# A change to a kernel

A Trainium2 kernel in raw Bass. Each change is traced through the code before it is run; then its result is given, and at the end why.

## The inputs

From the reference program:

~~~python
kernel_name = 'mk_adaln_ffn_d1_seqx_r8_3a8685'
~~~

The reference program's inputs, by name, type and shape:

~~~text
x: float32 [32, 32, 512]
itok_B_0_23: int32 [32]
L0_cond_W: float32 [512, 512]
L0_cond_b: float32 [512]
L0_cond_lora_As: float32 [32, 512, 16]
L0_cond_lora_Bs: float32 [32, 16, 512]
L0_ffn_router_w: float32 [512, 16]
L0_ffn_router_b: float32 [16]
L0_ffn_router_bias: float32 [16]
L0_ffn_ew1: float32 [16, 512, 128]
L0_ffn_eb1: float32 [16, 128]
L0_ffn_ew2: float32 [16, 512, 128]
L0_ffn_eb2: float32 [16, 128]
L0_ffn_ew3: float32 [16, 128, 512]
L0_ffn_eb3: float32 [16, 512]
L0_ffn_sw1: float32 [512, 256]
L0_ffn_sb1: float32 [256]
L0_ffn_sw2: float32 [512, 256]
L0_ffn_sb2: float32 [256]
L0_ffn_sw3: float32 [256, 512]
L0_ffn_sb3: float32 [512]
~~~

## The kernel

This version passes the check below. Parts that the changes do not touch are left out, as marked.

~~~python
from contextlib import ExitStack
import concourse.bass as bass
from concourse import mybir
F32 = mybir.dt.float32
F32R = mybir.dt.float32r
I32 = mybir.dt.int32
U32 = mybir.dt.uint32
BF16 = mybir.dt.bfloat16
ALU = mybir.AluOpType
ACT = mybir.ActivationFunctionType
AX = mybir.AxisListType
P = 128
SEQS, SEQ_LEN, DIM = 32, 32, 512
T = SEQS * SEQ_LEN
TILES = T // P
KC = DIM // P
SLOTS, RANK = 32, 16
LORA_SCALE = 32 / RANK
SEQ_PER_GROUP = P // RANK
COLS, QUARTER = 32, P // 32
GROUPS_L = SEQS * RANK // P
GT = T // GROUPS_L
E, INTER, SHARED = 16, 128, 256
GROUPS, PER_GROUP, LIM, K = 4, 4, 2, 2
PAIRS = 4
TOP = 8
BLOCKS = (K * T + E * (P - 1)) // P
FULL = K * T // P
BPAD = 32
W12 = KC * 2 * INTER
IC = SHARED // P
HALF = T // 2
XCHUNKS = GROUPS_L + 1
WARM_UP = 16
LOW_ON_PE = (5, 6, 7)
STACK = 96
BIG = 3.0e38
UNROLL = 4
AHEAD = UNROLL + 2
XT_RING = 4
EXPERTS_PER_LOAD = 4
ARENA_KIB = 180
LOOP_END = BLOCKS - BLOCKS % UNROLL
DRAINED = BLOCKS - LOOP_END
Y_RING = UNROLL
LOOP_AT, LEFT_AT, LOW_AT = range(BPAD, BPAD + 3)
STORED_AT, LOW_STORED_AT = BPAD + 4, BPAD + 4 + Y_RING
LOW_BLOCKS = (K * T - T) // P
# ... lines 49 to 52 left out
def program(nc, x, xT, seq_slot, condWT, cond_b, lora, router_w, router_b, router_bias,
            w12, b12, w3, b3s, sw12, sb12, sw3, out):
    xt_rows = nc.dram_tensor("xt_rows", (T, DIM), F32, kind="Internal").ap()
    y_rows = nc.dram_tensor("y_rows", (K * T + BLOCKS * P, DIM), F32, kind="Internal").ap()
    with ExitStack() as ctx:
        def sb(name, shape, dt=F32):
            return ctx.enter_context(nc.sbuf_tensor(name, shape, dt))
        def sem(name):
            return ctx.enter_context(nc.semaphore(name))
        bank = [ctx.enter_context(nc.psum_tensor(f"bank{i}", [P, 512], F32)) for i in range(8)]
        rw_raw = sb("rw_raw", [P, KC, E])
        rw_split = sb("rw_split", [P, KC, 2, E], F32R)
# ... lines 65 to 77 left out
        def at(kib, name, shape, dt=F32):
            return nc.alloc_sbuf_tensor_at(name, shape, dt, offset=arena_at + kib * 1024)
# ... lines 80 to 90 left out
        w3_sb = at(64, "w3_sb", [P, E * DIM])
        xtT_split = [(at(96, "xtT_h0", [P, KC, HALF], F32R), at(104, "xtT_l0", [P, KC, HALF], F32R)),
                     (at(112, "xtT_h1", [P, KC, HALF], F32R), at(120, "xtT_l1", [P, KC, HALF], F32R))]
        b12_sb = at(96, "b12_sb", [P, E * 2 * INTER])
        x_sb = at(112, "x_sb", [P, TILES, DIM])
        sw12_split = at(128, "sw12_h", [P, 2, KC, SHARED], F32R), at(136, "sw12_l", [P, 2, KC, SHARED], F32R)
        xgT_sb = at(128, "xgT_sb", [P, 2, KC, P])
        y_ring = at(132, "y_ring01", [P, 2, DIM]), at(176, "y_ring23", [P, 2, DIM])
        pre_sb = at(136, "pre_sb", [P, 2, 2 * INTER])
        gl_sb = at(138, "gl_sb", [P, 2, INTER])
        h_sb = at(139, "h_sb", [P, 2, INTER])
        hT_sb = at(140, "hT_sb", [P, 2, P])
        sw3_raw = at(144, "sw3_raw", [P, IC, DIM])
        sw3_split = at(148, "sw3_h", [P, IC, DIM], F32R), at(144, "sw3_l", [P, IC, DIM], F32R)
        xt_ring = at(148, "xt_ring01", [P, 2, DIM]), at(176, "xt_ring23", [P, 2, DIM])
        lora_raw = at(152, "lora_raw", [P, 2, 2 * DIM])
        loraA_sb = at(160, "loraA_sb", [P, 2, KC, P])
        loraB_split = at(168, "loraB_h", [P, 2, DIM], F32R), at(172, "loraB_l", [P, 2, DIM], F32R)
        onehot_off = at(152, "onehot_off", [P, K * TILES, P], F32R)
        hsT_sb = at(160, "hsT_sb", [P, IC, T])
        hsT_split = at(152, "hsT_h", [P, IC, T], F32R), at(160, "hsT_l", [P, IC, T], F32R)
        blk_tok = at(168, "blk_tok", [P, K * TILES, BPAD], F32R)
        blk_hit = at(172, "blk_hit", [P, K * TILES, BPAD])
        selpos = at(170, "selpos", [P, K, TILES, E])
        xg_sb = at(168, "xg_sb", [P, 4, DIM])
        sg_sb = at(176, "sg_sb", [P, 2, HALF])
        ident = sb("ident", [P, P])
        ones = sb("ones", [P, P])
        upper_b = sb("upper_b", [P, P], BF16)
        ones_b = sb("ones_b", [P, P], BF16)
        lmask = sb("lmask", [P, SEQ_PER_GROUP, SEQ_LEN])
        tri16 = sb("tri16", [P, E, E])
        cols_i = sb("cols_i", [P, P], I32)
        cols = sb("cols", [P, BPAD])
        part_i = sb("part_i", [P, 1], I32)
        part16_i = sb("part16_i", [P, 1], I32)
        part16 = sb("part16", [P, 1])
        slot_no_i = sb("slot_no_i", [P, BPAD], I32)
        both = sb("both", [2 * E, E])
        slot_i = sb("slot_i", [P, GROUPS_L], I32)
        slot_f = sb("slot_f", [P, GROUPS_L])
        slot_f2 = sb("slot_f2", [P, GROUPS_L])
        lora_row = sb("lora_row", [P, GROUPS_L], I32)
        lgT = sb("lgT", [2 * E, 2 * P])
        rb_col = sb("rb_col", [2 * E, 1])
        lgs = sb("lgs", [P, TILES, E])
        ex = sb("ex", [P, TILES, E])
        sc = sb("sc", [P, TILES, E])
        sc1 = sb("sc1", [P, TILES, E])
        best = sb("best", [P, TILES, TOP])
        best_at = sb("best_at", [P, TILES, TOP], U32)
        pick = sb("pick", [P, TILES, K], U32)
        val = sb("val", [P, K, TILES])
        tmp = sb("tmp", [P, TILES, E])
        red = sb("red", [P, TILES])
        red2 = sb("red2", [P, TILES])
# ... lines 147 to 152 left out
        base = sb("base", [P, E])
# ... lines 154 to 178 left out
        slot_no = sb("slot_no", [P, BPAD])
        seq_in, small_in, x_in, b12_in, sw3_in = (
            sem("seq_in"), sem("small_in"), sem("x_in"), sem("b12_in"), sem("sw3_in"))
        condW_in = [sem(f"condW_in{k}") for k in range(KC)]
        xT_in = [sem(f"xT_in{c}") for c in range(XCHUNKS)]
        sw12_in, experts_in = sem("sw12_in"), sem("experts_in")
        lora_in = [sem(f"lora_in{g}") for g in range(GROUPS_L)]
        condW_hi, condW_done, rw_hi, rw_done = sem("condW_hi"), sem("condW_done"), sem("rw_hi"), sem("rw_done")
        xT_hi, xT_done, sw12_hi, sw12_done = sem("xT_hi"), sem("xT_done"), sem("sw12_hi"), sem("sw12_done")
        loraA_copied, loraB_hi, loraB_done = (
            sem("loraA_copied"), sem("loraB_hi"), sem("loraB_done"))
        lhT_hi, lhT_done, xtT_hi, xtT_done = sem("lhT_hi"), sem("lhT_done"), sem("xtT_hi"), sem("xtT_done")
        pool_step, consts_ready = sem("pool_step"), sem("consts_ready")
        lora_row_ready = sem("lora_row_ready")
        loraA_turned, lh_done, lh_masked = sem("loraA_turned"), sem("lh_done"), sem("lh_masked")
        cond_done, xt_ready, xt_turned = sem("cond_done"), sem("xt_ready"), sem("xt_turned")
        xt_stored = [sem(f"xt_stored{s}") for s in range(XT_RING)]
        lgT_done, lgT_copied = sem("lgT_done"), sem("lgT_copied")
        logits_done, shifted, exp_done, dve_step = sem("logits_done"), sem("shifted"), sem("exp_done"), sem("dve_step")
        chosen_ready, counts_done, ranks_done, onehots_ready, slots_done = (
            sem("chosen_ready"), sem("counts_done"), sem("ranks_done"), sem("onehots_ready"), sem("slots_done"))
        hs_hi, hs_done, sw3_hi, sw3_done = sem("hs_hi"), sem("hs_done"), sem("sw3_hi"), sem("sw3_done")
        b3s_in, b3s_hi, b3s_done, gate_ones = sem("b3s_in"), sem("b3s_hi"), sem("b3s_done"), sem("gate_ones")
        ahead_read, low_known, low_stored = sem("ahead_read"), sem("low_known"), sem("low_stored")
# ... lines 203 to 218 left out
        def xT_place(g):
            return xT_raw2 if g == 2 else xT_raw[:, g % 3]
        def xt_place(i):
            return xt_ring[i % XT_RING // 2][:, i % 2, :]
        def y_place(s):
            return y_ring[s % Y_RING // 2][:, s % 2, :]
        def stored(eng, at, least):
            return [eng.value_load(eid[0:1, at + s:at + s + 1], min_val=16 * least // Y_RING,
                                   max_val=16 * -(-BLOCKS // Y_RING)) for s in range(Y_RING)]
        def cond_bank(i):
            return bank[(0, 1, 7)[i % 3]]
        def hidden_bank(u, m):
            return bank[((7, 0), (2, 3), (1, 5), (7, 6))[u][m]]
        def shared_bank(i):
            return bank[(7, 0, 1, 2, 3, 4, 5, 6)[i]]
        def low_tiles(first, i, n=1):
            return low_sb[:, bass.ds(first + i * DIM, n * DIM)]
        def low_at(eng):
            return eng.value_load(eid[0:1, LOW_AT:LOW_AT + 1], min_val=0, max_val=UPPER_W12)
        def last_group(eng):
            return eng.value_load(eid[0:1, LOOP_AT:LOOP_AT + 1], min_val=FULL - UNROLL, max_val=LOOP_END - UNROLL)
        def blocks_left(eng):
            return eng.value_load(eid[0:1, LEFT_AT:LEFT_AT + 1], min_val=0, max_val=DRAINED)
        def each_group(eng, first, top, group):
            with eng.Fori(first, FULL, UNROLL) as b:
                group(b)
            with eng.If(top >= FULL):
                with eng.Fori(FULL, LOOP_END, UNROLL) as b:
                    with eng.If(b < top + UNROLL):
                        group(b)
        def drained(eng, left, drain):
            for n in range(1, DRAINED + 1):
                with eng.If(left == n):
                    drain(n)
        def load_experts(eng, first, last, w_sb, w):
            n, width = min(EXPERTS_PER_LOAD, last - first), w.shape[-1]
            for e in range(first, last, n):
                eng.dma_start(w_sb[:, e * width:(e + n) * width].rearrange("p (e c) -> p e c", e=n),
                              w[e:e + n].rearrange("e p c -> p e c")).then_inc(experts_in, 16)
        def xT_chunk(c):
            return (0, slice(c, c + 1)) if c < 2 else (c - 1, slice(0, 2))
        block = ctx.enter_context(nc.Block())
        @block.sync
        def _(sp):
            sp.dma_start(slot_i[:], seq_slot).then_inc(seq_in, 16)
            def load_xT(c):
                g, tiles = xT_chunk(c)
                if c == 4:
                    sp.wait_ge(xT_done, 2)
                    sp.wait_ge(lh_done, 1)
                sp.dma_start(xT_place(g)[:, tiles],
                             xT.rearrange("(g i) p k t -> g p i k t", i=2)[g][:, tiles]).then_inc(xT_in[c], 16)
# ... lines 271 to 274 left out
            sp.dma_start(condb_sb[:], cond_b.partition_broadcast(P)).then_inc(small_in, 16)
            sp.dma_start(rw_raw[:], router_w).then_inc(small_in, 16)
            sp.dma_start(rb_col[:], router_b).then_inc(small_in, 16)
            sp.dma_start(rbias_sb[:], router_bias.partition_broadcast(P)).then_inc(small_in, 16)
            sp.dma_start(sb12_sb[:], sb12).then_inc(small_in, 16)
            sp.dma_start(b3s_raw[:], b3s).then_inc(b3s_in, 16)
            load_xT(3)
            sp.wait_ge(condW_done, KC)
            sp.dma_start(sw12_raw[:], sw12).then_inc(sw12_in, 16)
            sp.dma_start(sw3_raw[:], sw3).then_inc(sw3_in, 16)
            load_xT(4)
            for i in range(TILES):
                sp.wait_ge(xt_ready, i + 1)
                sp.dma_start(xt_rows[i * P:(i + 1) * P, :], xt_place(i)).then_inc(xt_stored[i % XT_RING], 16)
                if i % 2 == 1:
                    sp.wait_ge(cond_done, i + 1)
                    load_experts(sp, E // 2 + i - 1, E // 2 + i + 1, w12_sb, w12)
            sp.wait_ge(sw12_done, 2)
            sp.wait_ge(xT_done, XCHUNKS)
            load_experts(sp, 0, E, w3_sb, w3)
            sp.wait_ge(sh_up_done, IC)
            sp.dma_start(b12_sb[:], b12.partition_broadcast(P)).then_inc(b12_in, 16)
            sp.wait_ge(sh_up_done, 2 * IC)
            for i in range(TILES):
                sp.wait_ge(y_copied, UNROLL + i)
                sp.dma_start(x_sb[:, i, :], x[i * P:(i + 1) * P, :]).then_inc(x_in, 16)
            by_tile = y_rows[0:K * T, :].rearrange("(k i p) d -> k p i d", k=K, p=P)
            sp.wait_ge(low_known, 1)
            first = low_at(sp)
            low_counts = stored(sp, LOW_STORED_AT, LOW_BLOCKS)
            counts = stored(sp, STORED_AT, FULL)
# ... lines 306 to 322 left out
        @block.gpsimd
        def _(pool):
            pool.iota(part_i[:], pattern=[[0, 1]], base=0, channel_multiplier=1).then_inc(consts_ready, 1)
            pool.iota(cols_i[:], pattern=[[1, P]], base=0, channel_multiplier=0).then_inc(consts_ready, 1)
            pool.iota(slot_no_i[:], pattern=[[P, BPAD]], base=0, channel_multiplier=1).then_inc(consts_ready, 1)
            pool.memset(ident[:], 0.0).then_inc(pool_step, 1)
            pool.memset(lmask[:], LORA_SCALE).then_inc(pool_step, 1)
            pool.memset(ones[:], 1.0).then_inc(pool_step, 1)
            pool.memset(tri16[:], 1.0).then_inc(pool_step, 1)
            pool.memset(both[:], 0.0).then_inc(pool_step, 1)
            pool.wait_ge(pool_step, 5)
            pool.affine_select(out=ident[:], in_=ident[:], compare_op=ALU.not_equal, fill=1.0, base=0,
                               pattern=[[-1, P]], channel_multiplier=1).then_inc(consts_ready, 1)
            pool.affine_select(out=lmask[:], in_=lmask[:], compare_op=ALU.is_ge, fill=0.0, base=0,
                               pattern=[[-RANK, SEQ_PER_GROUP], [0, SEQ_LEN]],
                               channel_multiplier=1).then_inc(pool_step, 1)
            pool.wait_ge(pool_step, 6)
            pool.affine_select(out=lmask[:], in_=lmask[:], compare_op=ALU.is_ge, fill=0.0, base=RANK - 1,
                               pattern=[[RANK, SEQ_PER_GROUP], [0, SEQ_LEN]],
                               channel_multiplier=-1).then_inc(pool_step, 1)
            pool.wait_ge(pool_step, 7)
            pool.tensor_tensor(lmask[:, 0:QUARTER], lmask[:, 0:QUARTER], lmask[:, QUARTER:], ALU.add).then_inc(consts_ready, 1)
            def gather_lora(g):
                if g >= 2:
                    pool.wait_ge(loraA_turned, g - 1)
                    pool.wait_ge(loraB_done, g - 1)
                pool.indirect_dma_start(lora_raw[:, g % 2, :], None, lora,
                                        bass.IndirectOffsetOnAxis(ap=lora_row[:, g:g + 1], axis=0)).then_inc(lora_in[g], 16)
            pool.wait_ge(lora_row_ready, 1)
            gather_lora(0)
            gather_lora(1)
            for e in (0, E):
                pool.affine_select(out=both[:], in_=both[:], compare_op=ALU.not_equal, fill=1.0, base=-e,
                                   pattern=[[-1, E]], channel_multiplier=1).then_inc(pool_step, 1)
                pool.wait_ge(pool_step, 8 + e // E)
            pool.affine_select(out=upper_b[:], in_=ones[:], compare_op=ALU.is_gt, fill=0.0, base=0,
                               pattern=[[1, P]], channel_multiplier=-1).then_inc(consts_ready, 1)
            pool.tensor_copy(ones_b[:], ones[:]).then_inc(consts_ready, 1)
            pool.affine_select(out=tri16[:], in_=tri16[:], compare_op=ALU.is_gt, fill=0.0, base=0,
                               pattern=[[1, E], [-1, E]], channel_multiplier=0).then_inc(consts_ready, 1)
            gather_lora(2)
            gather_lora(3)
            pool.wait_ge(logits_done, PAIRS)
            pool.memset(gate[:], 0.0).then_inc(pool_step, 1)
            pool.wait_ge(pool_step, 10)
            pool.memset(gate[:, :, E:E + 1], 1.0).then_inc(gate_ones, 1)
            pool.memset(gate[:, :, 32 + E:32 + E + 1], 1.0).then_inc(gate_ones, 1)
            by_block = [P, K * TILES, BPAD]
            pool.wait_ge(blk_hit_ready, 1)
            pool.tensor_tensor(blk_tok[:], blk_hit[:], pair_row[:].unsqueeze(2).to_broadcast(by_block), ALU.mult
                               ).then_inc(blk_tok_ready, 1)
            pool.wait_ge(slot_tok_ready, 1)
            for s in range(XT_RING):
                pool.wait_ge(xt_stored[s], 16 * TILES // XT_RING)
            def gather(b):
                if b >= 4:
                    pool.wait_ge(xg_turned, b - 3)
                pool.indirect_dma_start(xg_sb[:, b % 4, :], None, xt_rows,
                                        bass.IndirectOffsetOnAxis(ap=slot_tok[:, b:b + 1], axis=0)
                                        ).then_inc(gathered[b % 4], 16)
            def scatter(b):
                pool.wait_ge(y_copied, b + 1)
                pool.indirect_dma_start(y_rows, bass.IndirectOffsetOnAxis(ap=slot_row[:, b:b + 1], axis=0),
                                        y_place(b), None).then_inc(y_scattered[b % Y_RING], 16)
            def group(g):
                for b in range(g * UNROLL, (g + 1) * UNROLL):
                    if b + AHEAD < BPAD:
                        gather(b + AHEAD)
                    scatter(b)
# ... lines 392 to 409 left out
        def _(act):
            def hi_xT(c):
                g, tiles = xT_chunk(c)
                act.wait_ge(xT_in[c], 16)
                act.copy(xT_split[g][0][:, tiles], xT_place(g)[:, tiles]).then_inc(xT_hi, 1)
            def hi_condW(k):
                act.wait_ge(condW_in[k], 16)
                act.copy(condW_split[0][:, k, :], condW_raw[:, k, :]).then_inc(condW_hi, 1)
            def hi_lora(g):
                act.wait_ge(loraA_turned, g + 1)
                if g >= 2:
                    act.wait_ge(lh_done, g - 1)
                act.copy(loraA_sb[:, g % 2], bank[5][:].rearrange("p (k r) -> p k r", k=KC)).then_inc(loraA_copied, 1)
                if g >= 2:
                    act.wait_ge(cond_done, 2 * g - 2)
                act.copy(loraB_split[0][:, g % 2], lora_raw[:, g % 2, DIM:2 * DIM]).then_inc(loraB_hi, 1)
            def hi_lhT(g):
                act.wait_ge(lh_masked, g + 1)
                if g >= 1:
                    act.wait_ge(cond_done, 2 * g)
                act.copy(lhT_split[0][:, 0:P], lhT_sb[:, 0:P]).then_inc(lhT_hi, 1)
            def hi_xtT(i):
                act.wait_ge(xt_turned, i + 1)
                n, t = i * P // HALF, i * P % HALF
                act.copy(xtT_split[n][0][:, :, t:t + P],
                         bank[2 + i % 2][:].rearrange("p (k t) -> p k t", k=KC)).then_inc(xtT_hi, 1)
            def exps(q):
                tiles = slice(2 * q, 2 * q + 2)
                act.wait_ge(shifted, q + 1)
                act.activation(ex[:, tiles], lgs[:, tiles], ACT.Exp).then_inc(exp_done, 1)
            def copy_lgT(q):
                act.wait_ge(lgT_done, q + 1)
                act.activation(lgT[:], bank[6][0:2 * E, 0:2 * P], ACT.Identity, bias=rb_col[:, 0:1]).then_inc(lgT_copied, 1)
            for k in (0, 1, 3):
                act.dma_start(condW_raw[:, k, :], condWT[k]).then_inc(condW_in[k], 16)
            hi_condW(0)
            hi_xT(0)
            for k in range(1, KC):
                hi_condW(k)
            hi_xT(1)
            hi_xT(2)
            hi_lora(0)
            hi_lhT(0)
            for i in range(TILES):
# ... lines 454 to 467 left out
                if i in (3, 4):
                    if i == 3:
                        act.wait_ge(sw12_in, 16)
                    act.copy(sw12_split[0][:, i - 3], sw12_raw[:, i - 3]).then_inc(sw12_hi, 1)
            copy_lgT(PAIRS - 1)
            exps(PAIRS - 1)
            for s in range(2, XT_RING):
                act.wait_ge(xt_stored[s], 16 * TILES // XT_RING)
            def gate_silu(u):
                act.wait_ge(sh_gate_done, u + 1)
                if u >= 2:
                    act.wait_ge(sh_hidden, u - 1)
                act.activation(sg_sb[:, u % 2, :], hidden_bank(u, 0)[:], ACT.Silu,
                               bias=sb12_sb[:, 0, u % IC:u % IC + 1]).then_inc(sh_silu, 1)
            def hi_hs(u):
                act.wait_ge(sh_hidden, u + 1)
                n, c = u // IC, u % IC
                act.copy(hsT_split[0][:, c, n * HALF:(n + 1) * HALF], hsT_sb[:, c, n * HALF:(n + 1) * HALF]).then_inc(hs_hi, 1)
            for u in range(3):
                gate_silu(u)
            act.wait_ge(slots_done, 1)
            hi_hs(0)
            hi_hs(1)
            for s in range(2):
                act.wait_ge(xt_stored[s], 16 * TILES // XT_RING)
            act.wait_ge(sw3_in, 16)
            act.copy(sw3_split[0][:], sw3_raw[:]).then_inc(sw3_hi, 1)
            hi_hs(2)
            act.wait_ge(b3s_in, 16)
            act.copy(b3s_split[:], b3s_raw[:]).then_inc(b3s_hi, 1)
            gate_silu(3)
            def copy_xgT(b, s):
                act.wait_ge(xg_turned, b + 1)
                act.copy(xgT_sb[:, s % 2], bank[s % 2][:].rearrange("p (k t) -> p k t", k=KC)).then_inc(xgT_copied, 1)
            def silu(b, s):
                act.wait_ge(pre_ready, b + 1)
                act.activation(gl_sb[:, s % 2, :], pre_sb[:, s % 2, 0:INTER], ACT.Silu).then_inc(act_ready, 1)
            def copy_hT(b, s):
                act.wait_ge(h_turned, b + 1)
                act.copy(hT_sb[:, s % 2, :], bank[4][:, 0:P]).then_inc(hT_copied, 1)
            def steps(b, s):
                copy_hT(b, s)
                copy_xgT(b + 2, s + 2)
                silu(b + 1, s + 1)
            act.wait_ge(sh_up_done, 2 * IC)
            copy_xgT(0, 0)
            copy_xgT(1, 1)
            for n in range(2):
                act.wait_ge(gateT_done, n + 1)
                act.copy(gateT[:, n * 512:(n + 1) * 512], bank[4 + n][0:STACK, :]).then_inc(gateT_copied, 1)
            silu(0, 0)
            hi_hs(3)
            act.wait_ge(eid_ready, 1)
            top = last_group(act)
            left = blocks_left(act)
            def group(b):
                for s in range(UNROLL):
                    steps(b + s, s)
            def drain(n):
                for s in range(n):
                    copy_hT(top + (UNROLL + s), s)
                    if s + 2 < n:
                        copy_xgT(top + (UNROLL + s + 2), s + 2)
                    if s + 1 < n:
                        silu(top + (UNROLL + s + 1), s + 1)
# ... lines 533 to 537 left out
        def _(dve):
            made = [0]
            def then(ins):
                made[0] += 1
                ins.then_inc(dve_step, 1)
                dve.wait_ge(dve_step, made[0])
            def over_tiles(ap, n=TILES):
                return ap.unsqueeze(1).to_broadcast([P, n, E])
            def over_experts(ap, n=TILES):
                return ap.unsqueeze(2).to_broadcast([P, n, E])
# ... lines 548 to 552 left out
            then(dve.tensor_scalar(slot_f2[:], slot_f[:], float(RANK), None, ALU.mult))
            dve.tensor_scalar(lora_row[:], slot_f2[:], part16[:, 0:1], None, ALU.add).then_inc(lora_row_ready, 1)
            then(dve.tensor_copy(cols[:], cols_i[:, 0:BPAD]))
            then(dve.tensor_copy(slot_no[:], slot_no_i[:]))
            then(dve.tensor_scalar(pair_row[:], slot_no[:, 0:K * TILES], float(-K * T), None, ALU.add))
            def rest(lo, whole, hi, made_sem):
                dve.tensor_tensor(lo, whole, hi.bitcast(F32), ALU.subtract).then_inc(made_sem, 1)
            def lo_condW(k):
                dve.wait_ge(condW_hi, k + 1)
                rest(condW_split[1][:, k, :], condW_raw[:, k, :], condW_split[0][:, k, :], condW_done)
            def lo_xT(c):
                g, tiles = xT_chunk(c)
                hi, lo = xT_split[g]
                dve.wait_ge(xT_hi, c + 1)
                rest(lo[:, tiles], xT_place(g)[:, tiles], hi[:, tiles], xT_done)
            def lo_lora(g):
                dve.wait_ge(loraB_hi, g + 1)
                rest(loraB_split[1][:, g % 2], lora_raw[:, g % 2, DIM:2 * DIM], loraB_split[0][:, g % 2], loraB_done)
            def mask_lh(g):
                dve.wait_ge(lh_done, g + 1)
                halves = "p (h t) -> p h t"
                dve.tensor_tensor(lhT_sb[:, 0:P].rearrange(halves, h=2),
                                  bank[4][:, 0:P // 2].unsqueeze(1).to_broadcast([P, 2, P // 2]),
                                  lmask[:, 0:QUARTER].rearrange("p q r -> p (q r)").rearrange(halves, h=2), ALU.mult
                                  ).then_inc(lh_masked, 1)
                dve.wait_ge(lhT_hi, g + 1)
                rest(lhT_split[1][:, 0:P], lhT_sb[:, 0:P], lhT_split[0][:, 0:P], lhT_done)
            def lo_xtT(i):
                dve.wait_ge(xtT_hi, i + 1)
                n, t = i * P // HALF, i * P % HALF
                rest(xtT_split[n][1][:, :, t:t + P], bank[2 + i % 2][:].rearrange("p (k t) -> p k t", k=KC),
                     xtT_split[n][0][:, :, t:t + P], xtT_done)
            lg = bank[6][:, 2 * P:3 * P].rearrange("p (i e) -> p i e", e=E)
            def shift_logits(q):
                tiles = slice(2 * q, 2 * q + 2)
                dve.wait_ge(logits_done, q + 1)
                then(dve.tensor_reduce(red[:, tiles], lg[:, tiles], AX.X, ALU.max))
                dve.tensor_tensor(lgs[:, tiles], lg[:, tiles], over_experts(red[:, tiles], 2), ALU.subtract).then_inc(shifted, 1)
            def choose(q):
                tiles = slice(2 * q, 2 * q + 2)
                dve.wait_ge(exp_done, q + 1)
                then(dve.tensor_reduce(red[:, tiles], ex[:, tiles], AX.X, ALU.add))
                then(dve.reciprocal(red2[:, tiles], red[:, tiles]))
                then(dve.tensor_tensor(tmp[:, tiles], ex[:, tiles], over_experts(red2[:, tiles], 2), ALU.mult))
                then(dve.tensor_tensor(sc[:, tiles], tmp[:, tiles], over_tiles(rbias_sb[:], 2), ALU.add))
                for i in range(2 * q, 2 * q + 2):
# ... lines 599 to 608 left out
                then(dve.tensor_tensor(sel[:, :, tiles], pick[:, tiles].rearrange("p i k -> p k i").unsqueeze(3).to_broadcast(by_pick),
                                       cols_i[:, 0:E].unsqueeze(1).unsqueeze(1).to_broadcast(by_pick), ALU.is_equal))
                dve.tensor_tensor(chosen[:, tiles], sel[:, 0, tiles], sel[:, 1, tiles], ALU.add).then_inc(chosen_ready, 1)
            lo_condW(0)
            lo_xT(0)
            for k in range(1, KC):
                lo_condW(k)
            lo_xT(1)
            lo_xT(2)
            lo_lora(0)
            dve.wait_ge(consts_ready, 5)
            mask_lh(0)
            dve.wait_ge(small_in, 16 * 5)
            dve.tensor_copy(rw_split[:, :, 0, :], rw_raw[:]).then_inc(rw_hi, 1)
            dve.wait_ge(rw_hi, 1)
            rest(rw_split[:, :, 1, :], rw_raw[:], rw_split[:, :, 0, :], rw_done)
            for i in range(TILES):
                dve.wait_ge(cond_done, i + 1)
                if i >= XT_RING:
                    dve.wait_ge(xt_stored[i % XT_RING], 16 * (i // XT_RING))
                dve.tensor_tensor(xt_place(i), cond_bank(i)[:], condb_sb[:], ALU.add).then_inc(xt_ready, 1)
                if i in (3, 5, 7):
                    shift_logits((i - 3) // 2)
# ... lines 632 to 644 left out
            def hidden(u):
                dve.wait_ge(sh_up_done, u + 1)
                dve.wait_ge(sh_silu, u + 1)
                n, c = u // IC, u % IC
                dve.scalar_tensor_tensor(out=hsT_sb[:, c, n * HALF:(n + 1) * HALF], in0=hidden_bank(u, 1)[:],
                                         scalar=sb12_sb[:, 1, c:c + 1], in1=sg_sb[:, u % 2, :],
                                         op0=ALU.add, op1=ALU.mult).then_inc(sh_hidden, 1)
            dve.wait_ge(consts_ready, 8)
            choose(PAIRS - 2)
# ... lines 654 to 669 left out
            NJ = K * TILES
# ... lines 671 to 682 left out
            then(dve.tensor_copy(slot_pair[:], bank[6][:, 0:BPAD]))
            dve.tensor_scalar(slot_tok[:], slot_pair[:], T - 1, None, ALU.bitwise_and).then_inc(slot_tok_ready, 1)
            dve.wait_ge(gate_ones, 2)
            twice = gate[:, :, 0:64].rearrange("p i (m c) -> p i m c", m=2)[:, :, :, 0:E].bitcast(F32R)
# ... lines 687 to 693 left out
            then(dve.tensor_scalar(nused[:], ends[0:1, E - 1:E], 1.0 / P, None, ALU.mult))
            dve.tensor_scalar(eid[0:1, LEFT_AT:LEFT_AT + 1], nused[:], DRAINED, None, ALU.bitwise_and).then_inc(left_ready, 1)
            then(dve.tensor_scalar(ngroups[:], nused[:], LOOP_END, None, ALU.bitwise_and))
            then(dve.tensor_copy(top_f[:], ngroups[:]))
# ... lines 698 to 720 left out
            def add_bias(b, s):
                e = dve.value_load(eid[0:1, bass.ds(b, 1)], min_val=0, max_val=E - 1)
                dve.wait_ge(a_done, b + 1)
                dve.tensor_tensor(pre_sb[:, s % 2, :], bank[2 + s % 2][:, 0:2 * INTER],
                                  b12_sb[:, bass.ds(e * (2 * INTER), 2 * INTER)], ALU.add).then_inc(pre_ready, 1)
            def times_up(b, s):
                dve.wait_ge(act_ready, b + 1)
                dve.tensor_tensor(h_sb[:, s % 2, :], gl_sb[:, s % 2, :], pre_sb[:, s % 2, INTER:], ALU.mult).then_inc(h_ready, 1)
            def copy_y(b, s):
                dve.wait_ge(y_done, b + 1)
                if not (isinstance(b, int) and b < Y_RING):
                    dve.wait_ge(y_scattered[s % Y_RING], (b - s % Y_RING) * (16 // Y_RING))
                dve.tensor_copy(y_place(s), bank[5 + s % 2][:]).then_inc(y_copied, 1)
            add_bias(0, 0)
            times_up(0, 0)
            def rest_hs(u):
                dve.wait_ge(hs_hi, u + 1)
                n, c = u // IC, u % IC
                unit = (slice(None), c, slice(n * HALF, (n + 1) * HALF))
                rest(hsT_split[1][unit], hsT_sb[unit], hsT_split[0][unit], hs_done)
            def rest_sw3(c):
                dve.wait_ge(sw3_hi, 1)
                rest(sw3_split[1][:, c, :], sw3_raw[:, c, :], sw3_split[0][:, c, :], sw3_done)
            def rest_b3s():
                dve.wait_ge(b3s_hi, 1)
                dve.tensor_tensor(b3s_split[32:64, :], b3s_raw[32:64, :], b3s_split[32:64, :].bitcast(F32), ALU.subtract
                                  ).then_inc(b3s_done, 1)
# ... lines 748 to 764 left out
            def group(b):
                for s in range(UNROLL):
                    add_bias(b + (s + 1), s + 1)
                    times_up(b + (s + 1), s + 1)
                    copy_y(b + s, s)
            def drain(n):
                for s in range(n):
                    if s + 1 < n:
                        add_bias(top + (UNROLL + s + 1), s + 1)
                        times_up(top + (UNROLL + s + 1), s + 1)
                    copy_y(top + (UNROLL + s), s)
# ... lines 776 to 778 left out
            def add_shared(i, last=False):
                dve.wait_ge(shared_done, i + 1)
                ins = dve.tensor_tensor(x_sb[:, i, :], x_sb[:, i, :], shared_bank(i)[:], ALU.add)
                if last:
                    ins.then_inc(acc_done, 1)
                else:
                    ins.then_inc(acc_shared, 1)
                    dve.wait_ge(acc_shared, i + 1)
            def add_low(i):
                then(dve.scalar_tensor_tensor(out=x_sb[:, i, :], in0=low_tiles(first, i), scalar=val[:, 0, i:i + 1],
                                              in1=x_sb[:, i, :], op0=ALU.mult, op1=ALU.add))
            def add_high(i, last=True):
                dve.wait_ge(high_in[i // 2], 16)
                ins = dve.scalar_tensor_tensor(out=x_sb[:, i, :], in0=high_sb[:, i, :], scalar=val[:, 1, i:i + 1],
                                               in1=x_sb[:, i, :], op0=ALU.mult, op1=ALU.add)
                if last:
                    ins.then_inc(acc_done, 1)
                else:
                    then(ins)
# ... lines 798 to 820 left out
        def _(pe):
            def product(out, a, b, start, stop):
                for n, (p, q) in enumerate(((0, 0), (0, 1), (1, 0))):
                    mm = pe.matmul(out, a[p], b[q], start=(start and n == 0), stop=(stop and n == 2))
                return mm
            def xT_tile(k, i):
                return [part[:, i % 2, k, :] for part in xT_split[i // 2]]
            def cond_w(i, first, last):
                if first == 0:
                    pe.wait_ge(xT_done, i + 1 if i < 2 else i // 2 + 2)
                    if i >= 3:
                        pe.wait_ge(xt_ready, i - 2)
                for k in range(first, last):
                    if i == 0:
                        pe.wait_ge(condW_done, k + 1)
                    product(cond_bank(i)[:], xT_tile(k, i), [part[:, k, :] for part in condW_split],
                            start=(k == 0), stop=False)
            def turn_lora(g):
                pe.wait_ge(lora_in[g], 16)
                for k in range(KC):
                    mm = pe.transpose(bank[5][:, k * P:(k + 1) * P], lora_raw[:, g % 2, k * P:(k + 1) * P], ident[:])
                mm.then_inc(loraA_turned, 1)
            def lora_h(g):
                pe.wait_ge(loraA_copied, g + 1)
                if g == 0:
                    pe.wait_ge(xT_in[0], 16)
                pe.wait_ge(xT_in[g + 1], 16)
                for k in range(KC):
                    for c in range(QUARTER):
                        cols, t = slice(c * COLS, (c + 1) * COLS), c % 2 * P // 2
                        mm = pe.matmul(bank[4][cols, 0:P // 2], loraA_sb[:, g % 2, k, cols],
                                       xT_place(g)[:, c // 2, k, t:t + P // 2], start=(k == 0), stop=(k == KC - 1))
                mm.then_inc(lh_done, 1)
            def cond_lora(g):
                pe.wait_ge(lhT_done, g + 1)
                pe.wait_ge(loraB_done, g + 1)
                for n, (p, q) in enumerate(((0, 0), (0, 1), (1, 0))):
                    for i in range(2 * g, 2 * g + 2):
                        rows = slice(i % 2 * P // 2, (i % 2 + 1) * P // 2)
                        mm = pe.matmul(cond_bank(i)[:], lhT_split[p][rows, 0:P], loraB_split[q][rows, g % 2, :],
                                       start=False, stop=(n == 2))
                        if n == 2:
                            mm.then_inc(cond_done, 1)
            def turn_xt(i):
                pe.wait_ge(xt_ready, i + 1)
                if i >= 2:
                    pe.wait_ge(xtT_done, i - 1)
                for k in range(KC):
                    mm = pe.transpose(bank[2 + i % 2][:, k * P:(k + 1) * P], xt_place(i)[:, k * P:(k + 1) * P], ident[:])
                mm.then_inc(xt_turned, 1)
            def logits_turned(q):
                pe.wait_ge(xtT_done, 2 * q + 2)
                if q >= 1:
                    pe.wait_ge(shifted, q)
                n, t = 2 * q * P // HALF, 2 * q * P % HALF
                for k in range(KC):
                    for part in range(2):
                        mm = pe.matmul(bank[6][0:2 * E, 0:2 * P], rw_split[:, k].rearrange("p m e -> p (m e)"),
                                       xtT_split[n][part][:, k, t:t + 2 * P],
                                       start=(k == 0 and part == 0), stop=(k == KC - 1 and part == 1))
                mm.then_inc(lgT_done, 1)
            def logits(q):
                if q == 0:
                    pe.wait_ge(pool_step, 9)
                pe.wait_ge(lgT_copied, q + 1)
                for i in range(2 * q, 2 * q + 2):
                    mm = pe.matmul(bank[6][:, 2 * P + i * E:2 * P + (i + 1) * E], lgT[:, (i % 2) * P:(i % 2 + 1) * P],
                                   both[0:2 * E, :], start=True, stop=True)
                mm.then_inc(logits_done, 1)
            def shared_up(u, parts=(0, 1), first=0, last=KC):
                n, c = u // IC, u % IC
                if u == 3 and first == 0 and parts[0] == 0:
                    pe.wait_ge(sh_hidden, 1)
                for m in parts:
                    if u == 3 and m == 1:
                        pe.wait_ge(slot_tok_ready, 1)
                    for k in range(first, last):
                        mm = product(hidden_bank(u, m)[:], [part[:, m, k, c * P:(c + 1) * P] for part in sw12_split],
                                     [part[:, k, :] for part in xtT_split[n]], start=(k == 0), stop=(k == KC - 1))
                    if last == KC:
                        mm.then_inc((sh_gate_done, sh_up_done)[m], 1)
# ... lines 902 to 939 left out
            shared_up(1, (0,))
            pe.wait_ge(chosen_ready, PAIRS)
            pe.wait_ge(consts_ready, 8)
            counts = bank[6][:, 3 * P:3 * P + E]
# ... lines 944 to 965 left out
            def turn_xg(b, s):
                pe.wait_ge(gathered[s % 4], ((b - s % 4) + 4) * 4)
                for k in range(KC):
                    mm = pe.transpose(bank[s % 2][:, k * P:(k + 1) * P], xg_sb[:, s % 4, k * P:(k + 1) * P], ident[:])
                mm.then_inc(xg_turned, 1)
            def expert_of(b):
                return pe.value_load(eid[0:1, bass.ds(b, 1)], min_val=0, max_val=E - 1)
            def up(b, s, e, first, last):
                if first == 0:
                    pe.wait_ge(xgT_copied, b + 1)
                for k in range(first, last):
                    mm = pe.matmul(bank[2 + s % 2][:, 0:2 * INTER], xgT_sb[:, s % 2, k, :],
                                   w12_sb[:, bass.ds(e * W12 + k * 2 * INTER, 2 * INTER)],
                                   start=(k == 0), stop=(k == KC - 1))
                if last == KC:
                    mm.then_inc(a_done, 1)
            def turn_h(b, s):
                if isinstance(b, int) and b == 0:
                    pe.wait_ge(gateT_copied, 2)
                    pe.wait_ge(sh_hidden, 4)
                pe.wait_ge(h_ready, b + 1)
                pe.transpose(bank[4][:, 0:P], h_sb[:, s % 2, :], ident[:]).then_inc(h_turned, 1)
            def down(b, s):
                e = expert_of(b)
                pe.wait_ge(hT_copied, b + 1)
                if not (isinstance(b, int) and b < 2):
                    pe.wait_ge(y_copied, b - 1)
                pe.matmul(bank[5 + s % 2][:], hT_sb[:, s % 2, :], w3_sb[:, bass.ds(e * DIM, DIM)],
                          start=True, stop=True).then_inc(y_done, 1)
            def steps(b, s):
                e = expert_of(b + 1)
                up(b + 1, s + 1, e, 0, KC // 2)
                turn_h(b, s)
                turn_xg(b + 2, s + 2)
                up(b + 1, s + 1, e, KC // 2, KC)
                down(b, s)
# ... lines 1002 to 1023 left out
            def group(b):
                for s in range(UNROLL):
                    steps(b + s, s)
            def drain(n):
                for s in range(n):
                    b = top + (UNROLL + s)
                    if s + 1 < n:
                        e = expert_of(b + 1)
                        up(b + 1, s + 1, e, 0, KC // 2)
                    turn_h(b, s)
                    if s + 2 < n:
                        turn_xg(b + 2, s + 2)
                    if s + 1 < n:
                        up(b + 1, s + 1, e, KC // 2, KC)
                    down(b, s)
# ... lines 1039 to 1062 left out
def kernel(x, itok_B_0_23, L0_cond_W, L0_cond_b, L0_cond_lora_As, L0_cond_lora_Bs, L0_ffn_router_w,
# ... lines 1064 to 1068 left out
    def chunks(w):
        w = np.asarray(w)
        return w.reshape(-1, P, w.shape[-1]).transpose(1, 0, 2)
    xf = np.asarray(x).reshape(T, DIM)
    w12 = np.concatenate([np.asarray(L0_ffn_ew1), np.asarray(L0_ffn_ew2)], axis=-1)
    w12 = w12.reshape(E, KC, P, 2 * INTER).transpose(0, 2, 1, 3).reshape(E, P, W12)
    b3s = np.concatenate([np.asarray(L0_ffn_eb3), np.asarray(L0_ffn_sb3)[None]], axis=0)
    b3s = np.tile(np.pad(b3s, ((0, 32 - E - 1), (0, 0))), (3, 1))
    laid = {
        "x": xf,
        "xT": xf.reshape(TILES, P, KC, P).transpose(0, 3, 2, 1),
        "seq_slot": np.repeat(np.asarray(itok_B_0_23), RANK).reshape(GROUPS_L, P).T,
        "condWT": np.asarray(L0_cond_W).T.reshape(KC, P, DIM),
        "cond_b": np.asarray(L0_cond_b),
        "lora": np.concatenate([np.asarray(L0_cond_lora_As).transpose(0, 2, 1),
                                np.asarray(L0_cond_lora_Bs)], axis=-1).reshape(SLOTS * RANK, 2 * DIM),
        "router_w": chunks(L0_ffn_router_w),
        "router_b": np.concatenate([np.asarray(L0_ffn_router_b), np.zeros(E, np.float32)])[:, None],
        "router_bias": np.asarray(L0_ffn_router_bias),
        "w12": w12,
        "b12": np.concatenate([np.asarray(L0_ffn_eb1), np.asarray(L0_ffn_eb2)], axis=-1).reshape(-1),
        "w3": np.asarray(L0_ffn_ew3),
        "b3s": b3s,
        "sw12": np.stack([chunks(L0_ffn_sw1), chunks(L0_ffn_sw2)], axis=1),
        "sb12": np.stack([np.asarray(L0_ffn_sb1).reshape(IC, P).T, np.asarray(L0_ffn_sb2).reshape(IC, P).T], axis=1),
        "sw3": chunks(L0_ffn_sw3),
    }
    nc = bacc.Bacc("TRN2", target_bir_lowering=False, num_devices=1)
    arrays, args = {}, []
    for name, a in laid.items():
        a = np.ascontiguousarray(a)
        arrays[f"in_{name}"] = a
        args.append(nc.dram_tensor(f"in_{name}", a.shape, mybir.dt.from_np(a.dtype), kind="ExternalInput").ap())
    args.append(nc.dram_tensor("out_0", (T, DIM), F32, kind="ExternalOutput").ap())
# ... lines 1103 to 1106 left out
~~~

## The check

Each version is built for the chip and then run in the instruction-level simulator with its race detector on. The run must end, and the outputs must be finite and agree with the reference within bounds. A version can fail by a data race, a semaphore race, a deadlock, NaN or inf, wrong values, a read of memory that it has not written, or a refusal by the build. The simulator fills memory that was never written with NaN and refuses most reads of bytes that still belong to an earlier tile. The race detector takes semaphore waits and drains, with what follows from them, as order. Queue order serves between TensorE's matmuls and transposes, except in the row-tile case below; on another engine it does not order a compute instruction's write after an earlier compute instruction's read, whatever the distance. It also counts as data races, when nothing orders them, two engines on one PSUM bank and 32-partition quadrant, reads included; two matmuls from different row tiles of one tiling mode into one bank and quadrant; and two Pool instructions in which different Q7 cores both read or both write the same 16 partitions, the cores being counted from each operand's start partition. A wait on an engine's compute instruction covers its earlier compute instructions. Most reads of SBUF or PSUM bytes last written under another tensor's name are refused, padding included.

## Change 1, to the kernel above

~~~diff
--- before.py
+++ after.py
@@ -100,6 +100,7 @@
         gl_sb = at(138, "gl_sb", [P, 2, INTER])
         h_sb = at(139, "h_sb", [P, 2, INTER])
         hT_sb = at(140, "hT_sb", [P, 2, P])
+        xtT_whole = at(144, "xtT_whole", [P, 2, KC, P])
         sw3_raw = at(144, "sw3_raw", [P, IC, DIM])
         sw3_split = at(148, "sw3_h", [P, IC, DIM], F32R), at(144, "sw3_l", [P, IC, DIM], F32R)
         xt_ring = at(148, "xt_ring01", [P, 2, DIM]), at(176, "xt_ring23", [P, 2, DIM])
@@ -126,13 +127,13 @@
         part16_i = sb("part16_i", [P, 1], I32)
         part16 = sb("part16", [P, 1])
         slot_no_i = sb("slot_no_i", [P, BPAD], I32)
-        both = sb("both", [2 * E, E])
+        both = sb("both", [P, E])
         slot_i = sb("slot_i", [P, GROUPS_L], I32)
         slot_f = sb("slot_f", [P, GROUPS_L])
         slot_f2 = sb("slot_f2", [P, GROUPS_L])
         lora_row = sb("lora_row", [P, GROUPS_L], I32)
-        lgT = sb("lgT", [2 * E, 2 * P])
-        rb_col = sb("rb_col", [2 * E, 1])
+        lgT = sb("lgT", [P, 2 * P])
+        rb_col = sb("rb_col", [P, 1])
         lgs = sb("lgs", [P, TILES, E])
         ex = sb("ex", [P, TILES, E])
         sc = sb("sc", [P, TILES, E])
@@ -185,8 +186,8 @@
         lora_in = [sem(f"lora_in{g}") for g in range(GROUPS_L)]
         condW_hi, condW_done, rw_hi, rw_done = sem("condW_hi"), sem("condW_done"), sem("rw_hi"), sem("rw_done")
         xT_hi, xT_done, sw12_hi, sw12_done = sem("xT_hi"), sem("xT_done"), sem("sw12_hi"), sem("sw12_done")
-        loraA_copied, loraB_hi, loraB_done = (
-            sem("loraA_copied"), sem("loraB_hi"), sem("loraB_done"))
+        loraA_copied, both_ready, xt_whole, loraB_hi, loraB_done = (
+            sem("loraA_copied"), sem("both_ready"), sem("xt_whole"), sem("loraB_hi"), sem("loraB_done"))
         lhT_hi, lhT_done, xtT_hi, xtT_done = sem("lhT_hi"), sem("lhT_done"), sem("xtT_hi"), sem("xtT_done")
         pool_step, consts_ready = sem("pool_step"), sem("consts_ready")
         lora_row_ready = sem("lora_row_ready")
@@ -281,7 +282,6 @@
             load_xT(3)
             sp.wait_ge(condW_done, KC)
             sp.dma_start(sw12_raw[:], sw12).then_inc(sw12_in, 16)
-            sp.dma_start(sw3_raw[:], sw3).then_inc(sw3_in, 16)
             load_xT(4)
             for i in range(TILES):
                 sp.wait_ge(xt_ready, i + 1)
@@ -292,6 +292,8 @@
             sp.wait_ge(sw12_done, 2)
             sp.wait_ge(xT_done, XCHUNKS)
             load_experts(sp, 0, E, w3_sb, w3)
+            sp.wait_ge(lgT_done, PAIRS)
+            sp.dma_start(sw3_raw[:], sw3).then_inc(sw3_in, 16)
             sp.wait_ge(sh_up_done, IC)
             sp.dma_start(b12_sb[:], b12.partition_broadcast(P)).then_inc(b12_in, 16)
             sp.wait_ge(sh_up_done, 2 * IC)
@@ -329,7 +331,7 @@
             pool.memset(lmask[:], LORA_SCALE).then_inc(pool_step, 1)
             pool.memset(ones[:], 1.0).then_inc(pool_step, 1)
             pool.memset(tri16[:], 1.0).then_inc(pool_step, 1)
-            pool.memset(both[:], 0.0).then_inc(pool_step, 1)
+            pool.memset(tmp[:], 0.0).then_inc(pool_step, 1)
             pool.wait_ge(pool_step, 5)
             pool.affine_select(out=ident[:], in_=ident[:], compare_op=ALU.not_equal, fill=1.0, base=0,
                                pattern=[[-1, P]], channel_multiplier=1).then_inc(consts_ready, 1)
@@ -351,10 +353,8 @@
             pool.wait_ge(lora_row_ready, 1)
             gather_lora(0)
             gather_lora(1)
-            for e in (0, E):
-                pool.affine_select(out=both[:], in_=both[:], compare_op=ALU.not_equal, fill=1.0, base=-e,
-                                   pattern=[[-1, E]], channel_multiplier=1).then_inc(pool_step, 1)
-                pool.wait_ge(pool_step, 8 + e // E)
+            pool.affine_select(out=tmp[:], in_=tmp[:], compare_op=ALU.not_equal, fill=1.0, base=0,
+                               pattern=[[-E, TILES], [-1, E]], channel_multiplier=1).then_inc(pool_step, 1)
             pool.affine_select(out=upper_b[:], in_=ones[:], compare_op=ALU.is_gt, fill=0.0, base=0,
                                pattern=[[1, P]], channel_multiplier=-1).then_inc(consts_ready, 1)
             pool.tensor_copy(ones_b[:], ones[:]).then_inc(consts_ready, 1)
@@ -364,7 +364,7 @@
             gather_lora(3)
             pool.wait_ge(logits_done, PAIRS)
             pool.memset(gate[:], 0.0).then_inc(pool_step, 1)
-            pool.wait_ge(pool_step, 10)
+            pool.wait_ge(pool_step, 9)
             pool.memset(gate[:, :, E:E + 1], 1.0).then_inc(gate_ones, 1)
             pool.memset(gate[:, :, 32 + E:32 + E + 1], 1.0).then_inc(gate_ones, 1)
             by_block = [P, K * TILES, BPAD]
@@ -431,15 +431,19 @@
             def hi_xtT(i):
                 act.wait_ge(xt_turned, i + 1)
                 n, t = i * P // HALF, i * P % HALF
-                act.copy(xtT_split[n][0][:, :, t:t + P],
-                         bank[2 + i % 2][:].rearrange("p (k t) -> p k t", k=KC)).then_inc(xtT_hi, 1)
+                if i >= 2:
+                    act.wait_ge(lgT_done, i // 2)
+                    act.wait_ge(xtT_done, i - 1)
+                act.copy(xtT_whole[:, i % 2], bank[2 + i % 2][:].rearrange("p (k t) -> p k t", k=KC)).then_inc(xt_whole, 1)
+                act.wait_ge(xt_whole, i + 1)
+                act.copy(xtT_split[n][0][:, :, t:t + P], xtT_whole[:, i % 2]).then_inc(xtT_hi, 1)
             def exps(q):
                 tiles = slice(2 * q, 2 * q + 2)
                 act.wait_ge(shifted, q + 1)
                 act.activation(ex[:, tiles], lgs[:, tiles], ACT.Exp).then_inc(exp_done, 1)
             def copy_lgT(q):
                 act.wait_ge(lgT_done, q + 1)
-                act.activation(lgT[:], bank[6][0:2 * E, 0:2 * P], ACT.Identity, bias=rb_col[:, 0:1]).then_inc(lgT_copied, 1)
+                act.activation(lgT[:], bank[6][:, 0:2 * P], ACT.Identity, bias=rb_col[:, 0:1]).then_inc(lgT_copied, 1)
             for k in (0, 1, 3):
                 act.dma_start(condW_raw[:, k, :], condWT[k]).then_inc(condW_in[k], 16)
             hi_condW(0)
@@ -490,8 +494,6 @@
             hi_hs(1)
             for s in range(2):
                 act.wait_ge(xt_stored[s], 16 * TILES // XT_RING)
-            act.wait_ge(sw3_in, 16)
-            act.copy(sw3_split[0][:], sw3_raw[:]).then_inc(sw3_hi, 1)
             hi_hs(2)
             act.wait_ge(b3s_in, 16)
             act.copy(b3s_split[:], b3s_raw[:]).then_inc(b3s_hi, 1)
@@ -517,6 +519,8 @@
                 act.copy(gateT[:, n * 512:(n + 1) * 512], bank[4 + n][0:STACK, :]).then_inc(gateT_copied, 1)
             silu(0, 0)
             hi_hs(3)
+            act.wait_ge(sw3_in, 16)
+            act.copy(sw3_split[0][:], sw3_raw[:]).then_inc(sw3_hi, 1)
             act.wait_ge(eid_ready, 1)
             top = last_group(act)
             left = blocks_left(act)
@@ -580,8 +584,7 @@
             def lo_xtT(i):
                 dve.wait_ge(xtT_hi, i + 1)
                 n, t = i * P // HALF, i * P % HALF
-                rest(xtT_split[n][1][:, :, t:t + P], bank[2 + i % 2][:].rearrange("p (k t) -> p k t", k=KC),
-                     xtT_split[n][0][:, :, t:t + P], xtT_done)
+                rest(xtT_split[n][1][:, :, t:t + P], xtT_whole[:, i % 2], xtT_split[n][0][:, :, t:t + P], xtT_done)
             lg = bank[6][:, 2 * P:3 * P].rearrange("p (i e) -> p i e", e=E)
             def shift_logits(q):
                 tiles = slice(2 * q, 2 * q + 2)
@@ -618,6 +621,9 @@
             lo_lora(0)
             dve.wait_ge(consts_ready, 5)
             mask_lh(0)
+            dve.wait_ge(pool_step, 8)
+            dve.tensor_reduce(both[:], tmp[:].rearrange("p j e -> p e j"), AX.X, ALU.add).then_inc(both_ready, 1)
+            dve.wait_ge(both_ready, 1)
             dve.wait_ge(small_in, 16 * 5)
             dve.tensor_copy(rw_split[:, :, 0, :], rw_raw[:]).then_inc(rw_hi, 1)
             dve.wait_ge(rw_hi, 1)
@@ -864,28 +870,27 @@
             def turn_xt(i):
                 pe.wait_ge(xt_ready, i + 1)
                 if i >= 2:
-                    pe.wait_ge(xtT_done, i - 1)
+                    pe.wait_ge(xt_whole, i - 1)
                 for k in range(KC):
                     mm = pe.transpose(bank[2 + i % 2][:, k * P:(k + 1) * P], xt_place(i)[:, k * P:(k + 1) * P], ident[:])
                 mm.then_inc(xt_turned, 1)
             def logits_turned(q):
-                pe.wait_ge(xtT_done, 2 * q + 2)
+                pe.wait_ge(xt_whole, 2 * q + 2)
                 if q >= 1:
                     pe.wait_ge(shifted, q)
-                n, t = 2 * q * P // HALF, 2 * q * P % HALF
-                for k in range(KC):
-                    for part in range(2):
-                        mm = pe.matmul(bank[6][0:2 * E, 0:2 * P], rw_split[:, k].rearrange("p m e -> p (m e)"),
-                                       xtT_split[n][part][:, k, t:t + 2 * P],
-                                       start=(k == 0 and part == 0), stop=(k == KC - 1 and part == 1))
+                for i in range(2):
+                    for k in range(KC):
+                        mm = pe.matmul(bank[6][k * COLS:(k + 1) * COLS, i * P:(i + 1) * P],
+                                       rw_split[:, k].rearrange("p m e -> p (m e)").bitcast(F32), xtT_whole[:, i, k, :],
+                                       start=True, stop=True)
                 mm.then_inc(lgT_done, 1)
             def logits(q):
                 if q == 0:
-                    pe.wait_ge(pool_step, 9)
+                    pe.wait_ge(both_ready, 1)
                 pe.wait_ge(lgT_copied, q + 1)
                 for i in range(2 * q, 2 * q + 2):
                     mm = pe.matmul(bank[6][:, 2 * P + i * E:2 * P + (i + 1) * E], lgT[:, (i % 2) * P:(i % 2 + 1) * P],
-                                   both[0:2 * E, :], start=True, stop=True)
+                                   both[:], start=True, stop=True)
                 mm.then_inc(logits_done, 1)
             def shared_up(u, parts=(0, 1), first=0, last=KC):
                 n, c = u // IC, u % IC
@@ -1083,7 +1088,7 @@
         "lora": np.concatenate([np.asarray(L0_cond_lora_As).transpose(0, 2, 1),
                                 np.asarray(L0_cond_lora_Bs)], axis=-1).reshape(SLOTS * RANK, 2 * DIM),
         "router_w": chunks(L0_ffn_router_w),
-        "router_b": np.concatenate([np.asarray(L0_ffn_router_b), np.zeros(E, np.float32)])[:, None],
+        "router_b": np.concatenate([np.asarray(L0_ffn_router_b), np.zeros(P - E, np.float32)])[:, None],
         "router_bias": np.asarray(L0_ffn_router_bias),
         "w12": w12,
         "b12": np.concatenate([np.asarray(L0_ffn_eb1), np.asarray(L0_ffn_eb2)], axis=-1).reshape(-1),
~~~

### Trace

1. The diff in order:
- New `xtT_whole` [P,2,KC,P] F32 at arena KiB 144.
- `both`, `lgT`, `rb_col` grow from 32 to 128 partitions, with the same bytes per partition.
- New semaphores `both_ready`, `xt_whole`.
- The SP load of `sw3_raw` moves from after `condW_done` to after the w3 loads and `sp.wait_ge(lgT_done, PAIRS)`.
- Pool builds a selector in `tmp`. `pool_step` totals drop by one.
- `hi_xtT` copies bank 2/3 to `xtT_whole`, then `xtT_whole` to the hi half. It gains waits on `lgT_done` and `xtT_done`.
- `copy_lgT` reads 128 partitions of bank 6.
- The ACT copy of sw3 moves after `hi_hs(3)`.
- `lo_xtT` reads `xtT_whole` instead of PSUM.
- DVE reduces `tmp` into `both`.
- `turn_xt` and `logits_turned` wait on `xt_whole`. The router product becomes four column tiles in plain F32, and `logits` sums 128 rows.
- `router_b` is padded to 128 rows.

2. Bytes of `xtT_whole`: 2·4·128·4 = 4096, so KiB 144 to 148. `sw3_raw` (2·512·4 = 4096) and `sw3_l` occupy the same range; `xt_ring01` starts at 148. The old sw3 DMA into 144 stood behind `condW_done` KC. The first write of `xtT_whole` follows `xt_turned` 1, hence `xt_ready` 1, `cond_done` 1 and PE's `condW_done` 4. That end is ordered.

3. Selector: `tmp` is zeroed, then set to 1 where p − 16j − e = 0. For p=0 this is j=0, e=0; for p=37, j=2, e=5; for p=127, j=7, e=15. Summing over j gives `both[p,e]` = 1 where p mod 16 = e. Pool's counts are 5 memsets, lmask 6 and 7, `tmp` 8, gate 9, matching the waits 8 and 9. The `tmp` memset is covered by the wait at 5. DVE's later rewrite of `tmp` in `choose` follows `dve.wait_ge(both_ready, 1)`, which closes that write after read.

4. Router product: for k=0, output partitions are 0:32; for k=3, 96:128; columns are 0:128 and 128:256. Each is a complete `start=True, stop=True` matmul with K=128, in different column tiles of one row tile. The row k·32+m·16+e holds a partial for expert e, so `both` sums eight terms. The bias sits only in rows 0 to 15 and is counted once. `start=True` clears bits, not the finished logits in columns 256 and up, as the Trainium skill's PSUM page says. Arithmetic holds.

5. Is `rw_split` complete without the old `xtT_done` wait? DVE writes it before its tile loop. `turn_xt(0)` waits `xt_ready` 1, a later DVE instruction, so it is covered.

6. In bank 6 the router product and `copy_lgT` now involve all four quadrants. `logits_turned(q)` waits `shifted` q, after DVE read the logits; that implies `logits_done` q and `lgT_copied` q, so the ACT read is over too. Before rewriting `lgT`, ACT waits `lgT_done` q+1, which covers PE's older `logits(q-1)`. No conflict.

7. Banks 2/3: `turn_xt(i)` for i≥2 waits `xt_whole` i−1. ACT is now the only reader of those transposes. For i=2 the value 1 covers tile 0; for i=7, the value 6 covers tile 5. Correct.

8. Can `hi_xtT(2)` deadlock on `lgT_done` 1? `logits_turned(0)` needs `xt_whole` 2, supplied by tiles 0 and 1. DVE runs `shift_logits(0)` at i=3, before `xt_ready` 5, so PE must issue `logits_turned(0)` before `turn_xt(4)`. Of `xt_whole`, turns 2 and 3 themselves wait only for 1 and 2. No cycle in the printed calls; the unprinted PE and ACT loops hold the order of the LoRA steps. For i=6, ACT waits `lgT_done` 3 and `xtT_done` 5, protecting slot 0 from PE and DVE tile 4.

9. `shared_up` has no printed `xtT_done` wait. For n=0, `xt_ready` 6, for which `turn_xt(5)` waits, is a DVE increment after the lo parts of tiles 0 to 3. For n=1, units 2 and 3 come after PE's `chosen_ready` PAIRS, late on DVE. These reads appear ordered.

10. The other end of KiB 144: who still reads `xtT_whole` when SP writes `sw3_raw`? For tile 7:
- ACT writes slot 1 and raises `xt_whole` to 8.
- PE `logits_turned(3)` may now run, raising `lgT_done` to 4.
- ACT's second copy reads slot 1 and raises `xtT_hi` to 8.
- DVE `lo_xtT(7)` waits `xtT_hi` 8, reads slot 1 and raises `xtT_done` to 8.

SP's only new wait is `lgT_done` 4. Formerly `logits_turned(3)` waited `xtT_done` 8, which would have carried both reads; that wait is gone. `lgT_done` 4 covers ACT's first copy and PE, not ACT's second copy nor DVE's read.

11. Could another SP wait cover them? `xt_ready` 8 and `cond_done` 8 precede `turn_xt(7)`, hence `lo_xtT(7)`. `xT_done` 5 is needed by `cond_w(6)`, earlier still. PE's `shifted` 3 comes from `shift_logits(2)`, issued immediately after the tile 7 add, so again before `lo_xtT(7)`. That leaves `sw12_done` 2. ACT makes its hi parts at i=3 and 4, and the DVE counterpart is in the left-out lines 632 to 644. Only if it stands after `lo_xtT(7)` would it close the gap; hi parts at tiles 3 and 4 make an earlier place more natural. `w3_sb` DMAs issued before sw3 on the SP queue do not order it: SP does not wait for their completion, and queue position orders no DVE read.

12. Remaining moves. The ACT copy into `sw3_h` at 148 still follows the `xt_stored` waits. It now sits after `hi_hs(3)`, whose input needs only units that precede sw3 use; DVE's `rest_sw3` follows `times_up(0, 0)`, fed by `silu(0, 0)`, which is before the copy. No wait cycle appears.

13. Weighing: selector, router arithmetic, bank 6 and bank 2/3 handoffs all hold. The weak place is the sw3 DMA write over KiB 144 to 148 against the reads of `xtT_whole` by `hi_xtT(7)`'s second copy and `lo_xtT(7)`. `lgT_done` no longer stands behind them, and the detector judges by waits, not by timing. The one unseen rescue is a late `sw12_done`. A data race is the forecast.

Verdict before the run: it fails with a data race (chance of passing: 35 in 100).

### Result

The version failed with a data race.

~~~text
RaceCondition: Single-core race (core 0)
WRITE(sw3_raw_88) without proper synchronization with prior op READ(xtT_whole_87) which is DVE instruction #80, but this WRITE is only synchronized with DVE instructions through #79. The current op is SDMA packets on HWDGE queue of SP (qSPDynamicHW) engines 0,1,2,3,4,5,6,7,8,9,10,11,12,13,14,15 (#30 on engine 0).
Prior Instruction I-1236 : DVE TensorTensor wait:S[xtT_hi]>=8 out=[dt.float32r@xtT_l1_75_set+384:[[2048, 128], [512, 4], [1, 128]]] in=[dt.float32@xtT_whole_87_set+512:[[1024, 128], [1, 512]], dt.float32@xtT_h1_74_set+384:[[2048, 128], [512, 4], [1, 128]]] op=AluOpType.subtract  update:S[xtT_done]++1
Current Instruction I-157 :  SP DMACopy wait:S[lgT_done]>=4 out=[dt.float32@sw3_raw_88_set:[[1024, 128], [1, 1024]]] in=[dt.float32@in_sw3_set:[[1024, 128], [1, 1024]]] queue=qSPDynamicHW mode=Copy oob_is_err=True cce_op=AluOpType.bypass single_packet=False ant_dge_precooked=True  update:S[sw3_in]+=16
~~~

## Trying a fix

Step 10 found it: DVE #80 is `lo_xtT(7)`, reading slot 1 (+512) behind `xtT_hi` 8; the SP write's `lgT_done` 4 reaches only DVE #79. The moved load also needs `xtT_done` 8, covering the DVE read and ACT's second copy; `lgT_done` 4 must stay for PE.

~~~diff
--- before.py
+++ after.py
@@ -294,4 +294,5 @@
             load_experts(sp, 0, E, w3_sb, w3)
             sp.wait_ge(lgT_done, PAIRS)
+            sp.wait_ge(xtT_done, TILES)
             sp.dma_start(sw3_raw[:], sw3).then_inc(sw3_in, 16)
             sp.wait_ge(sh_up_done, IC)
~~~

`xtT_done` 8 comes from `lo_xtT(7)` itself, which waits for ACT's `xtT_hi` 8, so every DVE and ACT read of `xtT_whole` precedes the load; `lgT_done` 4 covers PE. Neither count needs `sw3_in` or a later SP load in the printed code, so no wait cycle appears. No space or total changes. What remains is a second fault hidden behind the first, perhaps in the moved ACT copy or the left-out loops. Chance of passing: 87 in 100.

The patched version passed the check.

The passing run confirms that the added wait closes the race and that no second fault hid behind it in the check; the patched version was not run on a chip. The patch cures the fault and keeps every part of the change. It gives up the overlap of the sw3 load with ACT's second copy and DVE's subtract of the last tile.

## Why change 1 failed

A write must be ordered after every earlier read of its bytes, as the check's race rule and the message demand. Before the change, `lo_xtT` read PSUM, and in the printed code only `sw3_raw` and `sw3_l` used KiB 144 to 148 after `condW_done`. A chip would be exposed too: its engines are synchronised only by semaphores, and an early DMA would let the high or low parts of the last tile be computed from sw3 bytes. Whether the timing allows that is not run.

The trace in hindsight. The forecast was right, and step 10 decided it. Step 11 left `sw12_done` open because the matching DVE lines are left out; the message settles that no wait reached DVE #80. ACT's second copy, also named in step 10, is not in the message; the code shows it uncovered by `lgT_done`, and the patched version orders it through `xtT_done` 8. Step 9 rested on left-out loop order for the `shared_up` reads; the patched version adds no wait there and passed, so the check found those reads ordered.

To carry over. When a buffer is laid over bytes that are written again later, list every reader of the buffer and check that the waits before that write reach the last read of each, directly or through other waits. A consumer's completion semaphore can stop covering the side readers once that consumer's own wait is moved to an earlier event.
